# A change to a kernel

A Trainium2 kernel in Tile for eight cores. Each change is traced through the code before it is run; then its result is given, and at the end why.

## The reference

~~~python
import numpy as np
import jax
import jax.numpy as jnp
def _softmax(x, axis=-1):
    return jax.nn.softmax(x, axis=axis)
def _gelu(x):
    return jax.nn.gelu(x, approximate=True)
def _silu(x):
    return jax.nn.silu(x)
def _sigmoid(x):
    return jax.nn.sigmoid(x)
def _layernorm(x, axis=-1, eps=1e-5):
    m = jnp.mean(x, axis=axis, keepdims=True)
    v = jnp.var(x, axis=axis, keepdims=True)
    return (x - m) / jnp.sqrt(v + eps)
def _scatter_add(tgt, idx, src, axis=0):
    return tgt.at[idx].add(src)
def _segment_sum(src, seg, n):
    return jax.ops.segment_sum(src, seg, n)
kernel_name = 'mk_adj_preln_d1_adj_512_03c6d8'
def setup_float32(seed: int = 0):
    np.random.seed(seed)
    _w = jnp.asarray
    def _rec_inputs():
        import jax
        import jax.numpy as jnp
        _gk = jax.random.key(0)
        x = 7.34e-05 + 1 * jax.random.normal(jax.random.fold_in(_gk, 1), (16, 1024, 512), jnp.float32)
        _w = (1.0 + jnp.arange(1024, dtype=jnp.float32)) ** -0.5
        _w = _w / _w.mean()
        _pij = jnp.clip(0.015625 * _w[:, None] * _w[None, :], 0.0, 1.0)
        _a = jax.random.uniform(jax.random.fold_in(_gk, 2), (1024, 1024)) < _pij
        _a = jnp.logical_or(_a, jnp.swapaxes(_a, -1, -2))
        _a = jnp.logical_or(_a, jnp.eye(1024, dtype=bool))
        _af = _a.astype(jnp.float32)
        adj = _af
        return x, adj
    x, adj = _rec_inputs()
    def _L0_gnn_setup():
        import jax, jax.numpy as jnp
        import numpy as np
        B, N, D, H = (16, 1025, 512, 8)
        LN_EPS = 1e-05
        def _make_mask(key, n):
            n_proto = n - 1
            adj = jax.random.bernoulli(key, 0.03, (n_proto, n_proto)).astype(jnp.float32)
            adj = jnp.clip(adj + adj.T + jnp.eye(n_proto, dtype=jnp.float32), 0.0, 1.0)
            mask = jnp.zeros((n, n), dtype=jnp.float32)
            mask = mask.at[0, :].set(1.0).at[:, 0].set(1.0)
            mask = mask.at[1:, 1:].set(adj)
            return mask
        key = jax.random.key(0)
        ks = jax.random.split(key, 7)
        s = 1.0 / np.sqrt(D)
        return {'x': jax.random.normal(ks[0], (B, N, D), dtype=jnp.float32), 'w_qkv': jax.random.uniform(ks[1], (D, 3 * D), dtype=jnp.float32, minval=-s, maxval=s), 'w_proj': jax.random.uniform(ks[2], (D, D), dtype=jnp.float32, minval=-s, maxval=s), 'b_proj': jnp.zeros((D,), dtype=jnp.float32), 'ln_gamma': jnp.ones((D,), dtype=jnp.float32), 'ln_beta': jnp.zeros((D,), dtype=jnp.float32), 'attn_mask': _make_mask(ks[3], N)}
    _L0_gnn_all = _L0_gnn_setup()
    _L0_gnn_in = {k: v for k, v in _L0_gnn_all.items() if k in ('w_qkv', 'w_proj', 'b_proj', 'ln_gamma', 'ln_beta', )}
    del _L0_gnn_all
    return {
        "x": x,
        "adj": adj,
        "L0_gnn_w_qkv": _L0_gnn_in["w_qkv"],
        "L0_gnn_w_proj": _L0_gnn_in["w_proj"],
        "L0_gnn_b_proj": _L0_gnn_in["b_proj"],
        "L0_gnn_ln_gamma": _L0_gnn_in["ln_gamma"],
        "L0_gnn_ln_beta": _L0_gnn_in["ln_beta"],
    }
def reference_float32(x, adj, L0_gnn_w_qkv, L0_gnn_w_proj, L0_gnn_b_proj, L0_gnn_ln_gamma, L0_gnn_ln_beta):
    import jax
    import jax.numpy as jnp
    def _L0_gnn_ref(x, w_qkv, w_proj, b_proj, ln_gamma, ln_beta, attn_mask):
        import jax, jax.numpy as jnp
        import numpy as np
        B, N, D, H = (16, 1025, 512, 8)
        LN_EPS = 1e-05
        def _make_mask(key, n):
            n_proto = n - 1
            adj = jax.random.bernoulli(key, 0.03, (n_proto, n_proto)).astype(jnp.float32)
            adj = jnp.clip(adj + adj.T + jnp.eye(n_proto, dtype=jnp.float32), 0.0, 1.0)
            mask = jnp.zeros((n, n), dtype=jnp.float32)
            mask = mask.at[0, :].set(1.0).at[:, 0].set(1.0)
            mask = mask.at[1:, 1:].set(adj)
            return mask
        b, n, d = x.shape
        hd = d // H
        scale = hd ** (-0.5)
        qkv = (x @ w_qkv).reshape(b, n, 3, H, hd).transpose(2, 0, 3, 1, 4)
        q, k, v = (qkv[0], qkv[1], qkv[2])
        attn = jnp.einsum('bhnd,bhmd->bhnm', q, k) * scale
        attn = jnp.where(attn_mask[None, None] == 0, -jnp.inf, attn)
        attn = jax.nn.softmax(attn, axis=-1)
        o = jnp.einsum('bhnm,bhmd->bhnd', attn, v).transpose(0, 2, 1, 3).reshape(b, n, d)
        o = o @ w_proj + b_proj
        mu = jnp.mean(o, axis=-1, keepdims=True)
        var = jnp.mean(jnp.square(o - mu), axis=-1, keepdims=True)
        ln = (o - mu) * jax.lax.rsqrt(var + LN_EPS) * ln_gamma + ln_beta
        return o + ln
    h = jnp.maximum(_layernorm(x, axis=-1), 0.0)
    x = x + _L0_gnn_ref(h, L0_gnn_w_qkv, L0_gnn_w_proj, L0_gnn_b_proj, L0_gnn_ln_gamma, L0_gnn_ln_beta, adj)
    return x
_drawn_inputs = setup_float32
def setup_float32(seed=0):
    import zlib
    import numpy as np
    out = dict(_drawn_inputs(seed))
    spreads = {'L0_gnn_b_proj': (0.0, 0.1), 'L0_gnn_ln_gamma': (1.0, 0.2), 'L0_gnn_ln_beta': (0.0, 0.1)}
    factors = {}
    for name, (base, spread) in spreads.items():
        noise = np.random.default_rng([zlib.crc32(name.encode()), seed]).standard_normal(out[name].shape)
        drawn = base * np.exp(spread * noise) if base else spread * noise
        out[name] = jnp.asarray(drawn.astype(out[name].dtype))
    for name, factor in factors.items():
        out[name] = (out[name] * factor).astype(out[name].dtype)
    return out
def setup_inputs():
    return {k: jnp.asarray(v).astype(jnp.bfloat16) for k, v in setup_float32(0).items()}
def reference(**inputs):
    out = reference_float32(**{k: v.astype(jnp.float32) for k, v in inputs.items()})
    return jax.tree.map(lambda v: v.astype(jnp.bfloat16), out)
~~~

## The kernel

This version passes the check below. Parts that the changes do not touch are left out, as marked.

~~~python
from contextlib import ExitStack
import concourse.bass as bass
import concourse.tile as tile
from concourse import mybir
from concourse.kernels.custom_comms.mesh import tile_mesh_allgather_device
from concourse.libnrt import ArmIdentity
from concourse.replica_groups import get_dma_mask_from_physical
BF = mybir.dt.bfloat16
F32 = mybir.dt.float32
I32 = mybir.dt.int32
U8 = mybir.dt.uint8
ALU = mybir.AluOpType
ACTF = mybir.ActivationFunctionType
ET = mybir.EngineType
P = 128
N = 1024
D = 512
H = 8
NB = 2
EPS = 1e-5
PREFIX = "L0_gnn_"
CHUNKS = [(0, 0, 512), (0, 512, 512), (1, 0, 256), (1, 256, 256), (1, 512, 128), (1, 640, 128), (1, 768, 128), (1, 896, 128)]
LAT = 150
QLEAD = -8
VLEAD = -1
GS = 1
EARLY = 0
WARM = 11
LNT = 0
PK0 = 2
PKL = 2
PST = 4
PST2 = 2
POOL_MT = (0, 1, 2, 3)
ORDER = (0, 4, 1, 5, 2, 6, 3, 7)
BUFS = dict(T=3, r=2, P=22, E=6, z=3, o=4, z2=3, osb4=2, osb2=2, osb1=4, ot=3)
def input_shard_spec():
    cores = ("core_a", "core_b", "hbm")
    return {"x": (cores, None, None), "adj": (None, cores)}
class Buf:
    def __init__(self, tag, make):
        self.tag, self.make, self.users, self.t = tag, make, [], None
class Task:
    def __init__(self, key, opts, emit, deps=(), allocs=(), uses=(), score=False):
        self.key, self.opts, self.emit, self.score = key, opts, emit, score
        self.allocs = list(allocs)
        self.deps = [d for d in deps if d is not None]
        for b in uses:
            b.users.append(self)
        self.end = self.start = self.eng = None
        self.lag = 0
def plan(tasks, bufs, pre):
# ... lines 53 to 56 left out
    for k in tasks:
        todo = [d for d in k.deps if d.end is None]
        left[id(k)] = len(todo)
        k.base = 0
        for d in todo:
            outs.setdefault(id(d), []).append(k)
        for d in k.deps:
            if d.end is not None:
                k.base = max(k.base, d.end + LAT)
        if not todo:
            ready.append(k)
    scoring = False
    t = 0
    def slot(tag, ahead=0):
        r = ring.setdefault(tag, [])
        i = len(r) + ahead - bufs.get(tag, 1)
        if i < 0:
            return -LAT
        if i >= len(r):
            return None
        m = 0
        for u in r[i].users:
            if u.end is None:
                return None
            m = max(m, u.end)
        return m
    def ready_at(k):
        m = k.base
        for b in k.allocs:
            a = slot(b.tag)
            if a is None:
                return None
            m = max(m, a + LAT)
        return m
    while ready:
        progress = True
        while progress:
# ... lines 94 to 102 left out
            for k in cands:
# ... lines 104 to 133 left out
                for c in outs.get(id(k), ()):
                    own = len(c.opts) == 1 and e == c.opts[0][0]
                    c.base = max(c.base, k.end + k.lag + (0 if k.score and c.score else 60 if own else LAT))
                    left[id(c)] -= 1
                    if not left[id(c)]:
# ... lines 139 to 145 left out
        if not nxt:
            if len(order) < len(tasks):
                raise RuntimeError("plan stuck")
            break
        t = min(nxt)
    return order
def careful(tc, ins, out):
# ... lines 153 to 156 left out
    with ExitStack() as es:
        const = es.enter_context(tc.sbuf_pool(name="f_const", bufs=1))
        work = es.enter_context(tc.sbuf_pool(name="f_work", bufs=2))
        dram = es.enter_context(tc.tile_pool(name="f_dram", bufs=1, space=bass.MemoryType.DRAM))
        ps_s = es.enter_context(tc.psum_pool(name="f_ps_s", bufs=2))
        ps_r = es.enter_context(tc.psum_pool(name="f_ps_r", bufs=1))
        mine = dram.tile([NB * N, D], BF, name="f_mine", addr_space="Local")
        every = dram.tile([8, NB * N, D], BF, name="f_every", addr_space="Local")
        adj_mine = dram.tile([N, P], BF, name="f_adj_mine", addr_space="Local")
        adj_all = dram.tile([8, N, P], BF, name="f_adj_all", addr_space="Local")
        nc.sync.dma_start(out=adj_mine[:], in_=adj[:, :])
        tile_mesh_allgather_device(tc, adj_all[:], adj_mine[:], replica_groups=[list(range(8))])
        ident = const.tile([P, P], BF, name="f_ident")
# ... lines 170 to 172 left out
        mhalf = const.tile([P, 1], F32, name="f_mhalf")
        nc.gpsimd.memset(mhalf[:], -0.5)
        wqkv = const.tile([P, 4, 3 * D], BF, name="f_wqkv")
        nc.sync.dma_start(out=wqkv[:], in_=w_qkv[:, :].rearrange("(k p) e -> p k e", p=P))
        wp = const.tile([P, 4, D], BF, name="f_wp")
        nc.sync.dma_start(out=wp[:], in_=w_proj[:, :].rearrange("(k p) e -> p k e", p=P))
        bb, gb, be = (const.tile([P, D], BF, name=f"f_vec{i}") for i in range(3))
        for t, v in zip((bb, gb, be), vin):
            nc.sync.dma_start(out=t[:], in_=v[None, :].to_broadcast([P, D]))
        def normalise(dst, src):
            st = work.tile([P, 6], F32, name="f_st", tag="f_st")
            mv = work.tile([P, 2], F32, name="f_mv", tag="f_mv")
            rs = work.tile([P, 1], F32, name="f_rs", tag="f_rs")
            nc.vector.bn_stats(out=st[:], in_=src)
            nc.vector.bn_aggr(out=mv[:], in_=st[:])
            nc.gpsimd.tensor_scalar(out=rs[:], in0=mv[:, 1:2], scalar1=EPS, scalar2=None, op0=ALU.add)
            nc.gpsimd.tensor_tensor(out=rs[:], in0=rs[:], in1=mhalf[:], op=ALU.pow)
            nc.vector.tensor_scalar(out=dst, in0=src, scalar1=mv[:, 0:1], scalar2=rs[:], op0=ALU.subtract, op1=ALU.mult)
        def flip(dst, src, n):
            for k in range(0, n, 4):
                pt = ps_r.tile([P, 4, P], BF, name="f_pt", tag="f_pt")
                for j in range(4):
                    nc.tensor.transpose(pt[:, j, :], src[:, (k + j) * P:(k + j + 1) * P], ident[:])
                nc.scalar.copy(out=dst[:, k:k + 4, :], in_=pt[:])
        for b in range(NB):
            hT = const.tile([P, 4, N], BF, name="f_hT", tag="f_hT")
            qT = const.tile([64, H, N], BF, name="f_qT", tag="f_qT")
            kT = const.tile([64, H, N], BF, name="f_kT", tag="f_kT")
            vt = const.tile([P, 8, D], BF, name="f_vt", tag="f_vt")
            for t in range(8):
                xt = work.tile([P, D], BF, name="f_x", tag="f_x")
                nc.sync.dma_start(out=xt[:], in_=x[b, t * P:(t + 1) * P, :])
                z = work.tile([P, D], BF, name="f_z", tag="f_z")
                normalise(z[:], xt[:])
                nc.vector.tensor_scalar(out=z[:], in0=z[:], scalar1=0.0, scalar2=None, op0=ALU.max)
                flip(hT[:, :, t * P:(t + 1) * P], z, 4)
            for h in range(H):
                for i, dst in ((0, qT), (1, kT)):
                    for half in range(2):
                        ps = ps_r.tile([P, 512], F32, name="f_psq", tag="f_ps")
# ... lines 213 to 217 left out
            for t in range(8):
                ps = ps_r.tile([P, 512], F32, name="f_psv", tag="f_ps")
# ... lines 220 to 223 left out
            for t in range(8):
                ar = work.tile([P, N], BF, name="f_adj", tag="f_adj")
                nc.sync.dma_start(out=ar[:].rearrange("p (r c) -> p r c", r=8), in_=adj_all[:, t * P:(t + 1) * P, :].rearrange("r p c -> p r c"))
                drop = work.tile([P, N], F32, name="f_drop", tag="f_drop")
                nc.vector.tensor_scalar(out=drop[:], in0=ar[:], scalar1=0.0, scalar2=-3e38, op0=ALU.is_equal, op1=ALU.mult)
                osb = work.tile([P, D], BF, name="f_osb", tag="f_osb")
                for h in range(H):
                    S = ps_s.tile([P, N], F32, name="f_S", tag="f_S")
# ... lines 232 to 234 left out
                    sm = work.tile([P, N], F32, name="f_sm", tag="f_sm")
                    nc.vector.tensor_tensor(out=sm[:], in0=S[:], in1=drop[:], op=ALU.add)
                    mx = work.tile([P, 1], F32, name="f_mx", tag="f_mx")
                    nc.vector.tensor_reduce(out=mx[:], in_=sm[:], axis=mybir.AxisListType.X, op=ALU.max)
                    nc.vector.tensor_scalar(out=mx[:], in0=mx[:], scalar1=-0.125, scalar2=None, op0=ALU.mult)
                    pr = work.tile([P, N], BF, name="f_pr", tag="f_pr")
                    tot = work.tile([P, 1], F32, name="f_tot", tag="f_tot")
                    nc.scalar.activation(out=pr[:], in_=sm[:], func=ACTF.Exp, scale=0.125, bias=mx[:], accum_out=tot[:])
                    nc.vector.reciprocal(out=tot[:], in_=tot[:])
                    prT = work.tile([P, 8, P], BF, name="f_prT", tag="f_prT")
                    flip(prT, pr, 8)
                    po = ps_r.tile([P, 512], F32, name="f_po", tag="f_ps")
                    for m in range(8):
                        nc.tensor.matmul(po[:, 0:64], lhsT=prT[:, m, :], rhs=vt[:, m, h * 64:(h + 1) * 64],
                                         start=(m == 0), stop=(m == 7))
                    nc.vector.tensor_scalar(out=osb[:, h * 64:(h + 1) * 64], in0=po[:, 0:64], scalar1=tot[:], scalar2=None,
                                            op0=ALU.mult)
                ot = work.tile([P, 4, P], BF, name="f_ot", tag="f_ot")
                flip(ot, osb, 4)
                ps = ps_r.tile([P, 512], F32, name="f_psp", tag="f_ps")
                for k in range(4):
                    nc.tensor.matmul(ps[:], lhsT=ot[:, k, :], rhs=wp[:, k, :], start=(k == 0), stop=(k == 3))
                o = work.tile([P, D], BF, name="f_o", tag="f_o")
                nc.vector.tensor_tensor(out=o[:], in0=ps[:], in1=bb[:], op=ALU.add)
                z = work.tile([P, D], BF, name="f_z2", tag="f_z")
                normalise(z[:], o[:])
                xt = work.tile([P, D], BF, name="f_x2", tag="f_x")
                nc.sync.dma_start(out=xt[:], in_=x[b, t * P:(t + 1) * P, :])
                nc.vector.tensor_tensor(out=z[:], in0=z[:], in1=gb[:], op=ALU.mult)
                nc.vector.tensor_tensor(out=z[:], in0=z[:], in1=be[:], op=ALU.add)
                nc.vector.tensor_tensor(out=z[:], in0=z[:], in1=o[:], op=ALU.add)
                nc.vector.tensor_tensor(out=z[:], in0=z[:], in1=xt[:], op=ALU.add)
                nc.sync.dma_start(out=mine[b * N + t * P:b * N + (t + 1) * P, :], in_=z[:])
        tile_mesh_allgather_device(tc, every[:], mine[:], replica_groups=[list(range(8))])
        for r in range(8):
            for b in range(NB):
                nc.sync.dma_start(out=out[2 * r + b, :, :], in_=every[r, b * N:(b + 1) * N, :])
def kernel(tc, ins, outs):
    nc = tc.nc
    x, adj = ins["x"], ins["adj"]
    w_qkv, w_proj = ins[PREFIX + "w_qkv"], ins[PREFIX + "w_proj"]
    b_proj, gamma, beta = ins[PREFIX + "b_proj"], ins[PREFIX + "ln_gamma"], ins[PREFIX + "ln_beta"]
    out = outs[0]
    place = {}
    for k in range(512):
        a = ArmIdentity(k, n=512)
        place[(k // 128, a.logical)] = a.pa
    def route(k, arm, rank):
        base = arm.logical - arm.logical % 8
        src, dst = place[(k // 128, base + rank)], place[(k // 128, base)]
        return dst, get_dma_mask_from_physical(src.phys, dst.phys)
    outer = ExitStack()
    keep = outer.enter_context(tc.sbuf_pool(name="keep", bufs=1))
    with ExitStack() as es:
        const = es.enter_context(tc.sbuf_pool(name="const", bufs=1))
        work = es.enter_context(tc.sbuf_pool(name="work", bufs=2))
        small = es.enter_context(tc.sbuf_pool(name="small", bufs=6))
        dram = es.enter_context(tc.tile_pool(name="dram", bufs=1, space=bass.MemoryType.DRAM))
        ps_s = es.enter_context(tc.psum_pool(name="ps_s", bufs=BUFS["T"]))
        ps_r = es.enter_context(tc.psum_pool(name="ps_r", bufs=BUFS["r"]))
        pieces = [(ci, j, min(nn, 256)) for ci, (_, _, nn) in enumerate(CHUNKS) for j in range(0, nn, 256)]
        land = [dram.tile([8, rows, D], BF, name=f"land{i}", addr_space="Local") for i, (_, _, rows) in enumerate(pieces)]
        flags = keep.tile([P, 8, 1], F32, name="flags")
        verdict = keep.tile([P, 1], I32, name="verdict")
        maskT = [const.tile([P, 8, 512], I32, name=f"maskT{g}") for g in range(2)]
        maskb = const.tile([P, 8, 512], U8, name="maskb")
        cc = es.enter_context(
            tc.collective(replica_groups=[list(range(8))], shared_outs=[z[:] for z in land] + [flags[:]] + [maskb[:], maskT[1][:]],
                          sems=len(pieces) + 3)
        )
        es.enter_context(tc.manual_schedule(engines={ET.PE, ET.Activation, ET.DVE, ET.Pool, ET.SP}))
        engs = {"PE": nc.tensor, "ACT": nc.scalar, "DVE": nc.vector, "POOL": nc.gpsimd, "SP": nc.sync}
        tasks = []
        def task(*a, **k):
            t = Task(*a, **k)
            tasks.append(t)
            return t
        def wbuf(tag, shape, dt=BF):
            return Buf(tag, lambda: work.tile(shape, dt, name=tag, tag=tag, bufs=BUFS[tag]))
        def rbuf(shape, dt=F32):
            return Buf("r", lambda: ps_r.tile(shape, dt, name="r", tag="r"))
        def cbuf(tag, shape):
            return Buf(tag, lambda: const.tile(shape, BF, name=tag, tag=tag))
        def arrival(ns):
            k = Task(0, [], None)
            k.end = ns
            return k
        ident = const.tile([P, P], BF, name="ident")
        nc.gpsimd.memset(ident[:], 1.0)
        nc.gpsimd.affine_select(
            out=ident[:], in_=ident[:], compare_op=ALU.is_equal, fill=0.0, base=0,
            pattern=[[-1, P]], channel_multiplier=1,
        )
        pid = nc.gpsimd.partition_id()
        kinds = const.tile([P, 8, 2], F32, name="kinds")
        keepv = const.tile([P, 2], F32, name="keepv")
        for r in range(8):
            nc.gpsimd.memset(kinds[:, r, 0:1], 1.0 if r in POOL_MT else -1.0)
            nc.gpsimd.memset(kinds[:, r, 1:2], -1.0 if r in POOL_MT else 1.0)
        nc.gpsimd.tensor_copy(out=keepv[:], in_=kinds[:, bass.ds(pid, 1), :].rearrange("p a b -> p (a b)"))
        idle = work.tile([P, 512], BF, name="idle", tag="z2", bufs=BUFS["z2"])
        nc.vector.memset(idle[:], 0.0)
        warm = ps_s.tile([P, 512], F32, name="T", tag="T")
        for _ in range(WARM):
            nc.tensor.matmul(warm[:], lhsT=idle[:, 0:P], rhs=idle[:], start=True, stop=True)
        mhalf = const.tile([P, 4], F32, name="mhalf")
        nc.gpsimd.memset(mhalf[:], -0.5)
        xs, xin = [[], []], [[], []]
        def load_x(b, q, eng, ns):
            t = const.tile([P, 2, D], BF, name=f"x{b}_{q}")
            eng.dma_start(out=t[:], in_=x[b, 256 * q:256 * q + 256, :].rearrange("(t p) d -> p t d", p=P))
            xs[b] += [t[:, 0, :], t[:, 1, :]]
            a = arrival(ns)
            xin[b] += [a, a]
        wq, win = {}, {}
        def load_w(i, h, eng, ns):
            t = const.tile([P, 4, 256], BF, name=f"w{i}{h}")
            eng.dma_start(out=t[:], in_=w_qkv[:, i * D + h * 256:i * D + h * 256 + 256].rearrange("(k p) e -> p k e", p=P))
            for c in range(2):
                wq[(i, 2 * h + c)] = t[:, :, c * P:(c + 1) * P]
                win[(i, 2 * h + c)] = arrival(ns)
        wp = const.tile([P, 4, D], BF, name="wp")
# ... lines 357 to 377 left out
        for nm, v in (("bb", b_proj), ("gb", gamma), ("be", beta)):
            t = const.tile([P, D], BF, name=nm)
# ... lines 380 to 388 left out
        units, stream = [], []
        turns = [(ci, p) for ci in range(len(CHUNKS)) for p in range(4)]
        for ci, p in turns:
            b, n0, nn = CHUNKS[ci]
            g = 512 // nn
            last = ci == len(CHUNKS) - 1
            mts = (0, 1, 4, 5, 2, 3, 6, 7) if last else {1: ORDER, 2: (0, 1, 4, 5, 2, 3, 6, 7), 4: tuple(range(8))}[g]
            u = dict(ci=ci, b=b, n0=n0, nn=nn, p=p, P={}, first=len(stream))
            stream += [(u, list(mts[i:i + g])) for i in range(0, 8, g)]
            u["last"] = len(stream) - 1
            units.append(u)
        def need(b, p, half):
            return min(u["first"] for u in units if u["b"] == b and u["p"] == p and (u["n0"] >= 512) == (half == 1))
        hT = [Buf("hT0", lambda: const.tile([P, 4, N], BF, name="hT0", tag="hT0")), cbuf("hT1", [P, 4, N])]
        vt = [const.tile([P, 8, H, 65], BF, name=f"v{b}") for b in range(NB)]
        for b in range(NB):
            nc.gpsimd.memset(vt[b][:, :, :, 64:65], 1.0)
        def rstd(dst, var, n):
            ve = small.tile([P, n], F32, name="ve", tag=f"ve{n}")
            nc.gpsimd.tensor_scalar(out=ve[:], in0=var, scalar1=EPS, scalar2=None, op0=ALU.add)
            nc.gpsimd.tensor_tensor(out=dst, in0=ve[:], in1=mhalf[:, 0:n], op=ALU.pow)
        def copy(e, dst, src):
            if e == "ACT":
                nc.scalar.copy(out=dst, in_=src)
            else:
                nc.vector.tensor_copy(out=dst, in_=src)
        hin = {}
        lnst = {}
        ACT_STATS = ((0, 2),)
        EV = -1000
        def ln(b, t, key):
            q = (b, t // 2)
            if q in ACT_STATS:
                if t % 2 == 0:
                    return
                def sums(e):
                    lnst[q] = [const.tile([P, 2], F32, name=f"{nm}{b}_{t}") for nm in ("sm", "nm", "sq", "rs")]
                    for i in range(2):
                        nc.scalar.activation(out=wp[:, 0, :], in_=xs[b][t - 1 + i], func=ACTF.Copy, accum_out=lnst[q][0][:, i:i + 1])
                def mean(e):
                    nc.gpsimd.tensor_scalar(out=lnst[q][1][:], in0=lnst[q][0][:], scalar1=-1.0 / D, scalar2=None, op0=ALU.mult)
                def squares(e):
                    for i in range(2):
                        nc.scalar.activation(out=wp[:, 0, :], in_=xs[b][t - 1 + i], func=ACTF.Square,
                                             bias=lnst[q][1][:, i:i + 1], accum_out=lnst[q][2][:, i:i + 1])
                    while late_loads:
                        late_loads.pop(0)()
                def rs_(e):
                    ve = small.tile([P, 2], F32, name="ve", tag="ve2")
                    nc.gpsimd.tensor_scalar(out=ve[:], in0=lnst[q][2][:], scalar1=1.0 / D, scalar2=EPS, op0=ALU.mult, op1=ALU.add)
                    nc.gpsimd.tensor_tensor(out=lnst[q][3][:], in0=ve[:], in1=mhalf[:, 0:2], op=ALU.pow)
# ... lines 440 to 443 left out
            else:
                def stats(e):
                    lnst[q] = (small.tile([P, 2, 6], F32, name="st", tag="st"),
                               small.tile([P, 2, 2], F32, name="mv", tag="mv"),
                               small.tile([P, 2], F32, name="rs", tag="rs"))
                    st, mv, rs = lnst[q]
                    for i in range(2):
                        nc.vector.bn_stats(out=st[:, i, :], in_=xs[b][t - 1 + i])
                    for i in range(2):
                        nc.vector.bn_aggr(out=mv[:, i, :], in_=st[:, i, :])
# ... lines 454 to 456 left out
                def rs_(e):
                    rstd(lnst[q][2][:], lnst[q][1][:, :, 1], 2)
                r = task(key - 50, [("POOL", 950)], rs_, deps=[s])
            for tt in (t - 1, t):
                zb, pb = wbuf("z", [P, D]), rbuf([P, 4, P], BF)
                if b == 0 and tt >= LNT:
                    pb = Buf("T", lambda: ps_s.tile([P, 4, P], BF, name="T", tag="T"))
                def app(e, tt=tt, zb=zb):
                    if q in ACT_STATS:
                        nc.vector.tensor_scalar(
                            out=zb.t[:], in0=xs[b][tt], scalar1=lnst[q][1][:, tt % 2:tt % 2 + 1],
                            scalar2=lnst[q][3][:, tt % 2:tt % 2 + 1], op0=ALU.add, op1=ALU.mult)
                        return
                    st, mv, rs = lnst[q]
                    nc.vector.tensor_scalar(
                        out=zb.t[:], in0=xs[b][tt], scalar1=mv[:, tt % 2, 0:1], scalar2=rs[:, tt % 2:tt % 2 + 1],
                        op0=ALU.subtract, op1=ALU.mult)
                def tr(e, zb=zb, pb=pb):
                    for k in range(4):
                        nc.tensor.transpose(pb.t[:, k, :], zb.t[:, k * P:(k + 1) * P], ident[:])
                def ev(e, tt=tt, pb=pb):
                    dst = hT[b].t[:, :, tt * P:(tt + 1) * P]
                    if e == "ACT":
                        nc.scalar.activation(out=dst, in_=pb.t[:], func=ACTF.Relu)
                    else:
                        nc.vector.tensor_scalar(out=dst, in0=pb.t[:], scalar1=0.0, scalar2=None, op0=ALU.max)
                z = task(key - 20, [("DVE", 330)], app, deps=[r], allocs=[zb])
                x_ = task(key, [("PE", 430 if b == 0 else 270)], tr, deps=[z], allocs=[pb], uses=[zb])
                hin[(b, tt)] = task(EV + key, [("ACT", 480), ("DVE", 350)], ev, deps=[x_, hin.get((b, 0))],
                                    allocs=[hT[b]] if tt == 0 else [], uses=[pb])
                def xb(e, tt=tt):
                    engs[e].tensor_tensor(out=xs[b][tt], in0=xs[b][tt], in1=be[:], op=ALU.add)
# ... lines 489 to 494 left out
        def nz(e):
            nc.vector.tensor_scalar(out=adjl.t[:], in0=adjl.t[:], scalar1=0.0, scalar2=None, op0=ALU.is_equal)
# ... lines 497 to 499 left out
        def mtr(e, pb=pb):
            for j in range(8):
                nc.tensor.transpose(pb.t[:, j, :], adjl.t[:, j, :], ident[:])
        turned = task(-400, [("PE", 540)], mtr, deps=[binary], allocs=[pb], uses=[adjl])
        for g in range(2):
            mb = wbuf("P", [P, 512], I32 if g else U8)
            got = maskT[1] if g else maskb
            def mev(e, g=g, mb=mb, pb=pb):
                src = pb.t[:, :, 64 * g:64 * g + 64]
                dst = mb.t[:].rearrange("p (a j) -> p j a", j=8)
                if g:
                    nc.scalar.activation(out=dst, in_=src, func=ACTF.Identity, scale=keepv[:, 1:2], bias=keepv[:, 0:1])
                else:
                    nc.scalar.activation(out=dst, in_=src, func=ACTF.Copy, scale=-1.0, bias=1.0)
            def mbc(e, g=g, mb=mb, got=got):
                sem = cc.sems[len(pieces) + 1 + g]
                cc.remote_dma_broadcast_einops(got[:], mb.t[:], remote_sem=sem,
                                               repeat="R p f -> S p R f")
                cc.wait_inc(sem, 16, acquire=[got[:]])
# ... lines 519 to 523 left out
        for mt in range(8):
            def wid(e, mt=mt):
                one = 1.0 if mt in POOL_MT else -1.0
                if e == "ACT":
                    nc.scalar.activation(out=maskT[0][:, mt, :], in_=maskb[:, mt, :], func=ACTF.Copy, scale=one)
                else:
                    engs[e].tensor_scalar(out=maskT[0][:, mt, :], in0=maskb[:, mt, :], scalar1=one, scalar2=None, op0=ALU.mult)
            mrd[0][mt] = task(ORDER.index(mt) - 2, [("DVE", 600), ("ACT", 480)], wid, deps=[mrd[0][mt]])
        qk, qkb = {}, {}
        for b in range(NB):
            for p in range(4):
                for which, half in ((1, 0), (0, 0), (1, 1), (0, 1)):
# ... lines 536 to 538 left out
                    def mm(e, b=b, p=p, which=which, half=half, pb=pb):
                        for k in range(4):
                            nc.tensor.matmul(pb.t[:], lhsT=wq[(which, p)][:, k, :],
                                             rhs=hT[b].t[:, k, half * 512:half * 512 + 512], start=(k == 0), stop=(k == 3))
                    def ev(e, pb=pb, ob=ob):
                        copy(e, ob.t[:], pb.t[:])
                    if (b, half) == (0, 0) and p < EARLY:
                        pb.tag, pb.make = "T", lambda: ps_s.tile([P, 512], F32, name="T", tag="T")
                        a = None
                        for c in range(2):
                            def part(e, c=c, p=p, which=which, pb=pb):
                                for k in range(4):
                                    nc.tensor.matmul(pb.t[:, c * 256:c * 256 + 256], lhsT=wq[(which, p)][:, k, :],
                                                     rhs=hT[0].t[:, k, c * 256:c * 256 + 256], start=(k == 0), stop=(k == 3))
                            a = task(key - 50, [("PE", 640)], part, deps=[win[(which, p)], a] + [hin[(0, 2 * c + i)] for i in range(2)],
                                     allocs=[] if c else [pb], uses=[hT[0]])
                    else:
                        a = task(key, [("PE", 1060)], mm, deps=[win[(which, p)]] + [hin[(b, 4 * half + i)] for i in range(4)],
                                 allocs=[pb], uses=[hT[b]])
                    qk[(b, p, which, half)] = task(EV + key, [("DVE", 620), ("ACT", 480)], ev, deps=[a], allocs=[ob], uses=[pb])
                    qkb[(b, p, which, half)] = ob
        vrd = {}
        for b in range(NB):
            for p in range(4):
                for g in range(2):
                    pb = rbuf([P, 4, P])
                    key = need(b, p, 0) + VLEAD + 2 * g
                    def mm(e, b=b, p=p, g=g, pb=pb):
                        for i in range(4):
                            for k in range(4):
                                nc.tensor.matmul(pb.t[:, i, :], lhsT=hT[b].t[:, k, (4 * g + i) * P:(4 * g + i + 1) * P],
                                                 rhs=wq[(2, p)][:, k, :], start=(k == 0), stop=(k == 3))
                    def ev(e, b=b, p=p, g=g, pb=pb):
                        copy(e, vt[b][:, 4 * g:4 * g + 4, 2 * p:2 * p + 2, 0:64],
                             pb.t[:].rearrange("p m (h d) -> p m h d", h=2))
                    a = task(key, [("PE", 1060)], mm, deps=[win[(2, p)]] + [hin[(b, 4 * g + i)] for i in range(4)],
                             allocs=[pb], uses=[hT[b]])
                    vrd[(b, p, g)] = task(EV + key, [("DVE", 620), ("ACT", 480)], ev, deps=[a], uses=[pb])
        prev = None
        for s, (u, mts) in enumerate(stream):
            b, n0, nn, p, ci = u["b"], u["n0"], u["nn"], u["p"], u["ci"]
            g, qh = len(mts), n0 // 512
            T = Buf("T", lambda: ps_s.tile([P, 2, 512], F32, name="T", tag="T"))
            E, Pt = wbuf("E", [P, 512, 2]), wbuf("P", [P, 512, 2])
            khs = sorted({mt // 4 for mt in mts})
            def sc(e, b=b, p=p, n0=n0, nn=nn, qh=qh, mts=mts, T=T):
                qb = qkb[(b, p, 0, qh)].t
                for i, mt in enumerate(mts):
                    kb = qkb[(b, p, 1, mt // 4)].t
                    mo = (mt % 4) * P
                    for a in range(2):
                        r = slice(64 * a, 64 * a + 64)
                        nc.tensor.matmul(T.t[:, a, i * nn:(i + 1) * nn], lhsT=kb[r, mo:mo + P],
                                         rhs=qb[r, n0 % 512:n0 % 512 + nn], start=True, stop=True)
            def ex(e, T=T, E=E):
                nc.scalar.activation(out=E.t[:].rearrange("p n a -> p a n"), in_=T.t[:], func=ACTF.Exp, scale=0.125)
            prev = task(s, [("PE", 270)], sc, deps=[prev, qk[(b, p, 0, qh)]] + [qk[(b, p, 1, h)] for h in khs],
                        allocs=[T], uses=[qkb[(b, p, 0, qh)]] + [qkb[(b, p, 1, h)] for h in khs], score=True)
            x_ = task(s, [("ACT", 905)], ex, deps=[prev], allocs=[E], uses=[T])
            runs = []
            for i, mt in enumerate(mts):
                if runs and (mt in POOL_MT) == runs[-1][2]:
                    runs[-1][1] = i + 1
                else:
                    runs.append([i, i + 1, mt in POOL_MT])
            for ri, (i0, i1, pl) in enumerate(runs):
                def mk(e, E=E, Pt=Pt, i0=i0, i1=i1, pl=pl, mts=mts, n0=n0, nn=nn):
                    w = slice(i0 * nn, i1 * nn)
                    o_, i_ = (z.t[:].rearrange("p n a -> p (n a)").bitcast(I32)[:, w] for z in (Pt, E))
                    m = maskT[n0 // 512][:, mts[i0]:mts[i0] + i1 - i0, n0 % 512:n0 % 512 + nn]
                    if i1 - i0 == 1:
                        m = m[:, 0, :]
                    else:
                        o_, i_ = (z.rearrange("p (g n) -> p g n", n=nn) for z in (o_, i_))
                    engs[e].tensor_tensor(out=o_, in0=i_, in1=m, op=ALU.mult if pl else ALU.bitwise_and)
                n = (i1 - i0) * nn
                mtask = task(s - (40 if ci == len(CHUNKS) - 1 else 0), [("POOL", 100 + 2 * n)] if pl else [("DVE", 70 + 1.05 * n)], mk,
                             deps=[x_, u["P"][mts[0]][2] if ri else None] + [mrd[qh][mt] for mt in mts[i0:i1]], allocs=[Pt] if ri == 0 else [], uses=[E])
                for i in range(i0, i1):
                    u["P"][mts[i]] = (Pt, i * nn, mtask)
        recips = const.tile([P, NB, 8, H], F32, name="recips")
        ones = const.tile([P, P], BF, name="ones")
        nc.gpsimd.memset(ones[:], 1.0)
        allnorms = []
        for ci, (b, n0, nn) in enumerate(CHUNKS):
            nt = nn // P
            us = [u for u in units if u["ci"] == ci]
            osb = wbuf(f"osb{nt}", [P, nt, D])
            ysb = osb
            norms = []
            for u in us:
                for hs in ((0, 1),) if nt < 4 else ((0,), (1,)):
                    pb = rbuf([P, 512])
                    nh, h0 = len(hs), 2 * u["p"] + hs[0]
                    key = u["last"] + 2
                    def av(e, u=u, hs=hs, pb=pb, b=b, nt=nt):
                        for t in range(nt):
                            for j, a in enumerate(hs):
                                c = 65 * (t * len(hs) + j)
                                for i, mt in enumerate(ORDER):
                                    Pt, off, _ = u["P"][mt]
                                    nc.tensor.matmul(pb.t[:, c:c + 65],
                                                     lhsT=Pt.t[:, off + t * P:off + (t + 1) * P, a],
                                                     rhs=vt[b][:, mt, 2 * u["p"] + a, :], start=(i == 0), stop=(i == 7))
                    def nm(e, h0=h0, nh=nh, pb=pb, nt=nt, osb=osb, b=b, n0=n0):
                        o4 = pb.t[:, 0:65 * nt * nh].rearrange("p (t h e) -> p t h e", t=nt, h=nh)
                        r = recips[:, b, n0 // P:n0 // P + nt, h0:h0 + nh]
                        nc.vector.reciprocal(out=r, in_=o4[:, :, :, 64])
                        dst = osb.t[:, 0:nt, h0 * 64:(h0 + nh) * 64].rearrange("p t (h e) -> p t h e", h=nh)
                        nc.vector.tensor_tensor(out=dst, in0=o4[:, :, :, 0:64],
                                                in1=r[:, :, :, None].to_broadcast([P, nt, nh, 64]), op=ALU.mult)
# ... lines 650 to 656 left out
            for t in range(nt):
                pb, ot, pc, ob, z2 = rbuf([P, 4, P], BF), wbuf("ot", [P, 4, P]), rbuf([P, 512]), wbuf("o", [P, D]), wbuf("z2", [P, D])
                key = us[-1]["last"] + (2 + PST * t if nn == 512 else (PK0 if ci < 4 else PKL) + PST2 * t)
                sm = {}
                def pa(e, t=t, pb=pb, osb=osb):
                    for k in range(4):
                        nc.tensor.transpose(pb.t[:, k, :], osb.t[:, t, k * P:(k + 1) * P], ident[:])
                def pae(e, pb=pb, ot=ot):
                    copy(e, ot.t[:], pb.t[:])
                def pp(e, ot=ot, pc=pc):
                    for k in range(4):
                        nc.tensor.matmul(pc.t[:], lhsT=ot.t[:, k, :], rhs=wp[:, k, :], start=(k == 0), stop=(k == 3))
                def po(e, pc=pc, ob=ob):
                    nc.vector.tensor_tensor(out=ob.t[:], in0=pc.t[:], in1=bb[:], op=ALU.add)
                def st(e, ob=ob, sm=sm):
                    sm["st"] = small.tile([P, 6], F32, name="st2", tag="st2")
                    sm["mv"] = small.tile([P, 2], F32, name="mv2", tag="mv2")
                    sm["rs"] = small.tile([P, 1], F32, name="rs2", tag="rs2")
                    nc.vector.bn_stats(out=sm["st"][:], in_=ob.t[:])
                    nc.vector.bn_aggr(out=sm["mv"][:], in_=sm["st"][:])
                def rs(e, sm=sm):
                    rstd(sm["rs"][:], sm["mv"][:, 1:2], 1)
                    sm["nm"] = small.tile([P, 1], F32, name="nm2", tag="nm2")
                    nc.gpsimd.tensor_scalar(out=sm["nm"][:], in0=sm["mv"][:, 0:1], scalar1=sm["rs"][:], scalar2=-1.0,
                                            op0=ALU.mult, op1=ALU.mult)
                def zz(e, ob=ob, z2=z2, sm=sm):
                    if e == "ACT":
                        nc.scalar.activation(out=z2.t[:], in_=ob.t[:], func=ACTF.Identity, scale=sm["rs"][:], bias=sm["nm"][:])
                    else:
                        nc.vector.tensor_scalar(out=z2.t[:], in0=ob.t[:], scalar1=sm["rs"][:], scalar2=sm["nm"][:],
                                                op0=ALU.mult, op1=ALU.add)
                def zg(e, z2=z2):
                    nc.vector.tensor_tensor(out=z2.t[:], in0=z2.t[:], in1=gb[:], op=ALU.mult)
                def ox(e, ob=ob, b=b, i=n0 // P + t):
                    engs[e].tensor_tensor(out=ob.t[:], in0=ob.t[:], in1=xs[b][i], op=ALU.add)
                def yy(e, t=t, ob=ob, z2=z2, ysb=ysb):
                    engs[e].tensor_tensor(out=ysb.t[:, t, :], in0=z2.t[:], in1=ob.t[:], op=ALU.add)
                if ci == len(CHUNKS) - 1:
                    X = Buf("T", lambda: ps_s.tile([P, 4, P], BF, name="T", tag="T"))
                    Y = Buf("T", lambda: ps_s.tile([P, 512], F32, name="T", tag="T"))
                    w = None
                    for k0, k1 in ((0, 3), (3, 4)):
                        def pa2(e, k0=k0, k1=k1):
                            for k in range(k0, k1):
                                nc.tensor.transpose(X.t[:, k, :], osb.t[:, 0, k * P:(k + 1) * P], ident[:])
                        def pae2(e, k0=k0, k1=k1):
                            copy(e, ot.t[:, k0:k1, :], X.t[:, k0:k1, :])
                        def pp2(e, k0=k0, k1=k1):
                            if k0 == 0:
                                nc.tensor.matmul(Y.t[:], lhsT=ident[:], rhs=bb[:], start=True, stop=False)
                            for k in range(k0, k1):
                                nc.tensor.matmul(Y.t[:], lhsT=ot.t[:, k, :], rhs=wp[:, k, :], start=False, stop=(k == 3))
                        b1 = task(key, [("PE", 70 * (k1 - k0))], pa2, deps=norms[k0:k1] + [prev, w],
                                  allocs=[] if k0 else [X], uses=[osb])
                        b2 = task(EV + key, [("DVE", 80 + 70 * (k1 - k0)), ("ACT", 170 + 80 * (k1 - k0))][::-1 if k0 == 0 else 1], pae2, deps=[b1],
                                  allocs=[] if k0 else [ot], uses=[X])
                        w = task(key, [("PE", 270 * (k1 - k0) + (0 if k0 else 270))], pp2, deps=[b2, wpin, vin, w],
                                 allocs=[] if k0 else [Y], uses=[ot])
                    def st2(e):
                        sm["st"] = small.tile([P, 6], F32, name="st2", tag="st2")
                        sm["mv"] = small.tile([P, 2], F32, name="mv2", tag="mv2")
                        sm["rs"] = small.tile([P, 1], F32, name="rs2", tag="rs2")
                        nc.vector.bn_stats(out=sm["st"][:], in_=Y.t[:])
                        nc.vector.bn_aggr(out=sm["mv"][:], in_=sm["st"][:])
                    def zz2(e):
                        nc.vector.tensor_scalar(out=z2.t[:], in0=Y.t[:], scalar1=sm["mv"][:, 0:1], scalar2=sm["rs"][:],
                                                op0=ALU.subtract, op1=ALU.mult)
                    def ox2(e, b=b, i=n0 // P):
                        nc.vector.tensor_tensor(out=ob.t[:], in0=Y.t[:], in1=xs[b][i], op=ALU.add)
                    def rs2(e):
                        rstd(sm["rs"][:], sm["mv"][:, 1:2], 1)
                    b3 = task(key, [("DVE", 820)], st2, deps=[w], uses=[Y])
                    b4 = task(key - 500, [("POOL", 800)], rs2, deps=[b3])
                    b5 = task(key, [("DVE", 600)], ox2, deps=[b3, hin[("x", b, n0 // P)]], allocs=[ob], uses=[Y])
                    b6 = task(key, [("DVE", 600)], zz2, deps=[b4, b5], allocs=[z2], uses=[Y])
                    b7 = task(key, [("DVE", 340)], zg, deps=[b6], uses=[z2])
                    ys.append(task(key, [("DVE", 340)], yy, deps=[b7], uses=[ob, z2]))
                    continue
                a1 = task(key, [("PE", 270)], pa, deps=norms, allocs=[pb], uses=[osb])
                a2 = task(EV + key, [("DVE", 350), ("ACT", 480)], pae, deps=[a1], allocs=[ot], uses=[pb])
                a3 = task(key, [("PE", 1060)], pp, deps=[a2, wpin], allocs=[pc], uses=[ot])
                a4 = task(EV + key, [("DVE", 620)], po, deps=[a3, vin], allocs=[ob], uses=[pc])
                a5 = task(key, [("DVE", 820)], st, deps=[a4], uses=[ob])
                a6 = task(key - 500, [("POOL", 1050)], rs, deps=[a5])
                a7 = task(key, [("DVE", 330), ("ACT", 480)], zz, deps=[a6], allocs=[z2], uses=[ob])
                a8 = task(key, [("DVE", 340)], zg, deps=[a7], uses=[z2])
                a9 = task(key, [("DVE", 340), ("POOL", 1110)][:1 if ci > 2 else 2], ox, deps=[a7, hin[("x", b, n0 // P + t)]], uses=[ob])
                ys.append(task(key, [("DVE", 340), ("POOL", 1110)][:1 if ci > 2 else 2], yy, deps=[a8, a9], uses=[ob, z2]))
            for pi, (pc_, j0, rows) in enumerate(pieces):
                if pc_ != ci:
                    continue
                r0, t0, tn = n0 + j0, j0 // P, rows // P
                def ship(e, pi=pi, b=b, r0=r0, rows=rows, t0=t0, tn=tn, ysb=ysb):
                    y = ysb.t[:, t0:t0 + tn, :]
                    ld = land[pi]
                    slot = cc.sems[pi]
                    own = out[b, r0:r0 + rows, :].rearrange("(t p) d -> p t d", p=P)
                    others = out.rearrange("(r b) n d -> b r n d", b=2)[b, 1:8, r0:r0 + rows, :].rearrange("r (a n) d -> a r (n d)", a=16)
                    src = ld[1:8].rearrange("r (a n) d -> a r (n d)", a=16)
                    for k, arm in enumerate(tc.SwitchCoreId([ET.Pool, ET.SP], n=512)):
                        rank = arm.logical % 8
                        if rank:
                            pa, m = route(k, arm, rank)
                            cc.remote_dma(
                                ld[rank].rearrange("(t p) d -> p t d", p=P), y,
                                remote_sem=slot, pid=pa.pnc, routing_id=pa.rid, dma_engine_mask=m)
                        else:
                            cc.wait_entry_barrier(synchronizes=[ld[:]])
                            inc = sum(route(k, arm, r)[1].bit_count() for r in range(1, 8))
                            cc.wait_inc(slot, inc, acquire=[ld[:]])
                            nc.sync.dma_start(out=own, in_=y)
                            nc.sync.dma_start(out=others, in_=src)
                sh = task(us[-1]["last"] + (6 if t0 + tn == nt else 2), [("POOL", 900)], ship, deps=ys[t0:t0 + tn] + ([sh] if pi else []))
                ysb.users.append(sh)
        okt = const.tile([P, 1], BF, name="okt")
        okf = const.tile([P, 1], F32, name="okf")
        fb_ = rbuf([P, 1])
        def ck1(e):
            flat = recips[:].rearrange("p b t h -> p (b t h)")
            lo = const.tile([P, NB * 8 * H], BF, name="lo")
            nc.vector.tensor_scalar(out=lo[:], in0=flat, scalar1=1e-20, scalar2=None, op0=ALU.is_ge)
            nc.vector.scalar_tensor_tensor(out=lo[:], in0=flat, scalar=1e20, in1=lo[:], op0=ALU.is_le, op1=ALU.mult)
            nc.vector.tensor_reduce(out=okt[:], in_=lo[:], axis=mybir.AxisListType.X, op=ALU.min)
        def ck2(e):
            nc.tensor.matmul(fb_.t[:], lhsT=ones[:], rhs=okt[:], start=True, stop=True)
        def ck3(e):
            nc.vector.tensor_scalar(out=okf[:], in0=fb_.t[:], scalar1=float(P), scalar2=None, op0=ALU.is_ge)
        def ck4(e):
            cc.remote_dma_broadcast_einops(flags[:], okf[:], remote_sem=cc.sems[len(pieces)],
                                           repeat="R p f -> S p R f")
            cc.wait_inc(cc.sems[len(pieces)], 16, acquire=[flags[:]])
        def ck5(e):
            nc.vector.tensor_reduce(out=verdict[:], in_=flags[:].rearrange("p r f -> p (r f)"),
                                    axis=mybir.AxisListType.X, op=ALU.min)
        LATE = len(stream)
        c1 = task(LATE + 3, [("DVE", 900)], ck1, deps=allnorms + ys)
        c2 = task(LATE + 3, [("PE", 200)], ck2, deps=[c1], allocs=[fb_])
        c3 = task(EV, [("DVE", 150)], ck3, deps=[c2], uses=[fb_])
        c4 = task(LATE, [("POOL", 1000)], ck4, deps=[c3, sh])
        task(10 * LATE, [("DVE", 150)], ck5, deps=[c4] + ys)
        order = plan(tasks, BUFS, pre)
        for k in order:
            for b in k.allocs:
                b.t = b.make()
            k.emit(k.eng)
    good = nc.values_load(verdict[0:1, 0:1], min_val=0, max_val=1)
    with tc.If(good == 0):
        careful(tc, ins, out)
    outer.close()
~~~

## The check

Each version is built for the chip and then run in the instruction-level simulator with its race detector on. The run must end, and the outputs must be finite and agree with the reference within bounds. A version can fail by a data race, a semaphore race, a deadlock, NaN or inf, wrong values, a read of memory that it has not written, or a refusal by the build. The simulator fills memory that was never written with NaN and refuses most reads of bytes that still belong to an earlier tile. Tile gives a tile its slot at its first write; tiles of one tag take their slots in the order in which the code first writes them, while other ready work may be reordered; a deadlock over slots is found when the kernel is built.

## Change 1, to the kernel above

~~~diff
--- before.py
+++ after.py
@@ -591,7 +591,7 @@
                         nc.tensor.matmul(T.t[:, a, i * nn:(i + 1) * nn], lhsT=kb[r, mo:mo + P],
                                          rhs=qb[r, n0 % 512:n0 % 512 + nn], start=True, stop=True)
             def ex(e, T=T, E=E):
-                nc.scalar.activation(out=E.t[:].rearrange("p n a -> p a n"), in_=T.t[:], func=ACTF.Exp, scale=0.125)
+                nc.scalar.activation(out=E.t[:].rearrange("p n a -> p a n"), in_=T.t[:], func=ACTF.Exp, scale=0.5)
             prev = task(s, [("PE", 270)], sc, deps=[prev, qk[(b, p, 0, qh)]] + [qk[(b, p, 1, h)] for h in khs],
                         allocs=[T], uses=[qkb[(b, p, 0, qh)]] + [qkb[(b, p, 1, h)] for h in khs], score=True)
             x_ = task(s, [("ACT", 905)], ex, deps=[prev], allocs=[E], uses=[T])
~~~

### Trace

1. The diff has one hunk, in `ex`. It alters `scale=0.125` to `scale=0.5` in the Exp activation. The instruction still reads `T.t` (PSUM, tag `T`) and writes `E.t` (SBUF, tag `E`). No buffer, tag, shape, semaphore, index or dependency moves.

2. Legality and ordering. An ACTIVATE computes func(scale * in + bias), and the Trainium skill (ScalarE: Activation LUTs) allows an immediate scale, so 0.5 encodes like 0.125. The task keeps `[("ACT", 905)]`, `deps=[prev]`, `allocs=[E], uses=[T]`, so the plan receives identical inputs. Parts of `plan` are left out, but no argument to it changed. The order, the slots of `T` (3) and `E` (6), and every semaphore remain as they were. That closes races, deadlock, unwritten reads and build refusals.

3. Is the scale compensated elsewhere? The reference has `scale = hd ** (-0.5)` with hd = 512 // 8 = 64, so 0.125. In the kernel, `sc` multiplies `kb[r, mo:mo + P]` with `qb[...]` over 64 rows per head. Those tiles are filled by `ev`, which calls `copy(e, ob.t[:], pb.t[:])` with no factor, from matmuls of `wq` and `hT`. The weights `wq` come by DMA from `w_qkv`; `load_w` as printed applies no factor. `hT` holds the ReLU of the normalised x, also unscaled. Thus T holds raw q·k, and the only scaling is in `ex`. The fast path now computes exp(4 · score), where score is the correct scaled logit.

4. Does the normalisation cancel it? In `av`, column 64 of `vt` is 1.0, so `o4[:, :, :, 64]` is the sum of masked E, and `nm` multiplies by its reciprocal. That removes a factor common to a row, not an exponent multiplied by 4: each weight becomes the fourth power of the correct one, renormalised. The first unit (chunk 0, p = 0, mts (0,)), a middle one (chunk 2, nn = 256, two mts) and the last (chunk 7, nn = 128, four mts) all run the same `ex`, so every query row of both batches is affected.

5. Can overflow or NaN occur? h is relu of a unit normal, so E[h²] ≈ 0.5. The weights are uniform in ±1/sqrt(512), variance 1/1536. A q or k element has variance about 512 · 0.5 / 1536 ≈ 0.167. A 64-term dot product then has standard deviation about 8 · 0.167 = 1.33. With 0.5 the exponent has deviation about 0.67; even a six-sigma score gives about 4, and exp(4) ≈ 55. Denominators stay moderate, and the diagonal of adj keeps each row nonempty. No overflow.

6. Could the fallback repair the result? `ck1` tests the reciprocals between 1e-20 and 1e20. Sums from about one to a few thousand pass it, so `okt` stays 1, `okf` becomes 1 and `verdict` is 1. `tc.If(good == 0)` is therefore not taken, and `careful`, which still uses `scale=0.125`, does not overwrite the output. The range check detects overflow only, not temperature.

7. Is the difference large enough to see? Only variation over keys matters. The varying part of k has variance about 512 · 0.34 / 1536 ≈ 0.113, so the varying logit has deviation about sqrt(64 · 0.167 · 0.113) ≈ 1.1 before scaling. That gives 0.14 with 0.125 and 0.55 with 0.5. Relative weights change by roughly 0.4. A late row has about 17 neighbours, so the change of an attention output is about 0.4 · 0.34 / sqrt(17) ≈ 0.033. The projection multiplies deviations by about sqrt(1/3), giving 0.019.

8. Does the layer norm hide that? The projected o has a constant part of about 0.13, a varying part of about 0.05 and a bias of 0.1, so deviation about 0.17. The LN in `st`, `rs`, `zz` divides by it: 0.019 / 0.17 ≈ 0.11 absolute in ln, against an output x + o + ln of deviation about 1.4. That is near 8 percent for the many low-degree rows, smaller for the high-degree rows, and far above bf16 rounding of about 0.4 percent. The check's bounds are not printed, which leaves a small doubt.

9. Forecast: nothing in scheduling, memory or legality moves, and values stay finite. The only fault is certain on every schedule: a softmax with four times the correct logit scale, not undone anywhere printed and not caught by the verdict. Its size, amplified by the layer norm, should exceed the bounds. The version should end with wrong values.

Verdict before the run: it gives wrong values (chance of passing: 8 in 100).

### Result

The version gave wrong values.

~~~text
AssertionError: relative error 7.860136e-02 > 2e-2
assert 0.0786013556008008 < 0.02
~~~

## Trying a fix

Steps 3 and 4 found this fault; the relative error 7.860136e-02 against 2e-2 is close to step 8's estimate. A repair that leaves `scale=0.5` in place has to supply the missing factor 0.25 before `ex`; the q eviction in `ev` does so exactly.

~~~diff
--- before.py
+++ after.py
@@ -541,6 +541,11 @@
                             nc.tensor.matmul(pb.t[:], lhsT=wq[(which, p)][:, k, :],
                                              rhs=hT[b].t[:, k, half * 512:half * 512 + 512], start=(k == 0), stop=(k == 3))
-                    def ev(e, pb=pb, ob=ob):
-                        copy(e, ob.t[:], pb.t[:])
+                    def ev(e, pb=pb, ob=ob, which=which):
+                        if which:
+                            copy(e, ob.t[:], pb.t[:])
+                        elif e == "ACT":
+                            nc.scalar.activation(out=ob.t[:], in_=pb.t[:], func=ACTF.Copy, scale=0.25)
+                        else:
+                            nc.vector.tensor_scalar(out=ob.t[:], in0=pb.t[:], scalar1=0.25, scalar2=None, op0=ALU.mult)
                     if (b, half) == (0, 0) and p < EARLY:
                         pb.tag, pb.make = "T", lambda: ps_s.tile([P, 512], F32, name="T", tag="T")
~~~

The patch multiplies only q by 0.25, a power of two that rounds nothing further in bf16, so 0.25 * 0.5 gives the reference's 0.125 in every chunk. Both engine choices of `ev` carry the factor, and k, v and `careful` keep theirs. The task list, tiles and counts stay the same. The remaining risk is a left-out line between the q tiles and `sc`, which is small. Chance of passing: 96 in 100.

The patched version passed the check.

The run confirms that 0.25 on q with `scale=0.5` in `ex` brings the outputs within the bound; the patched version was not run on a chip. The patch cures the fault and adds no task or dependency. It keeps the line of the change but gives up any sharper softmax, since the net factor is again 0.125. The k branch of `ev`, or `scale` in `ex` itself, could be mended instead.

## Why change 1 failed

The rule comes from the code: the factors on q, k and the exponential must multiply to the reference's `hd ** (-0.5)`. Before the change, `scale=0.125` in `ex` supplied it all. A chip would be harmed too, because the Trainium skill (ScalarE: Activation LUTs) states that an ACTIVATE computes func(scale * in + bias), so it would apply 0.5 faithfully; that is not run.

The trace in hindsight. The forecast was right, by the real cause. Steps 3 and 4 decided it. Step 6 rightly expected the verdict to be blind to it, though its "detects overflow only" is too narrow: the `is_le` test against 1e20 in `ck1` also catches sums near zero.

One number in step 8 is false: "output x + o + ln of deviation about 1.4". Since ln is o normalised, the two add coherently to about 1.17, and with x of about 1 the deviation is about 1.54.

Steps 7 and 8 are estimates, and step 8 had no printed bound; the result bears out the size of the output error, but not each figure on the way to it. Step 2 rested partly on the left-out lines of `plan`, but only on its inputs being unchanged. The pass of the patched version bears out that the missing factor was the whole fault.

To carry over. When a change alters the scale inside a softmax's exponential, compare it with the reference's factor and look for a compensating factor in the operands; row normalisation cannot undo it, and a range check on the sums need not notice it.
